# A change to a kernel

A Trainium2 kernel in Tile for eight cores. Each change is traced through the code before it is run; then its result is given, and at the end why.

## The inputs

From the reference program:

~~~python
kernel_name = 'mk_adj_ffn_d1_adj_r2_2548f5'
_drawn_inputs = setup_float32
def setup_float32(seed: int=0):
    np.random.seed(seed)
    _w = jnp.asarray
    def _rec_inputs():
        import jax
        import jax.numpy as jnp
        _gk = jax.random.key(0)
        x = -0.0002928 + 1 * jax.random.normal(jax.random.fold_in(_gk, 1), (8192, 128), jnp.float32)
        _w = (1.0 + jnp.arange(8192, dtype=jnp.float32)) ** (-0.5)
        _w = _w / _w.mean()
        _pij = jnp.clip(0.000488281 * _w[:, None] * _w[None, :], 0.0, 1.0)
        _a = jax.random.uniform(jax.random.fold_in(_gk, 2), (8192, 8192)) < _pij
        _a = jnp.logical_or(_a, jnp.eye(8192, dtype=bool))
        _af = _a.astype(jnp.float32)
        _af = _af * jax.random.uniform(jax.random.fold_in(_gk, 3), (8192, 8192), jnp.float32, 0.05, 6.10351e-05)
        adj = _af
        return (x, adj)
    x, adj = _rec_inputs()
    def _L0_gnn_setup():
        import jax, jax.numpy as jnp
        import numpy as np
        N_NODES = 8192
        D_FEAT = 128
        key = jax.random.key(0)
        k1, k2, k3, k4 = jax.random.split(key, 4)
        X = jax.random.normal(k1, (N_NODES, D_FEAT), dtype=jnp.float32)
        A_hat = jax.random.uniform(k2, (N_NODES, N_NODES), dtype=jnp.float32) / N_NODES
        w = jax.random.uniform(k3, (N_NODES,), dtype=jnp.float32)
        W_agg = jax.random.normal(k4, (D_FEAT, D_FEAT), dtype=jnp.float32) / np.sqrt(D_FEAT)
        return {'X': X, 'A_hat': A_hat, 'w': w, 'W_agg': W_agg}
    _L0_gnn_all = _L0_gnn_setup()
    _L0_gnn_in = {k: v for k, v in _L0_gnn_all.items() if k in ('w', 'W_agg')}
    del _L0_gnn_all
    def _L0_ffn_setup():
        import jax, jax.numpy as jnp
        import numpy as np
        C = 128
        HID = 512
        E = 8
        TEMP = 1.0
        key = jax.random.key(0)
        ks = jax.random.split(key, 7)
        x = jax.random.normal(ks[0], (8, 8192, C), dtype=jnp.float32)
        W1 = jax.random.normal(ks[1], (C, HID), dtype=jnp.float32) * 0.02
        b1 = jnp.zeros((HID,), dtype=jnp.float32)
        Wg = jax.random.normal(ks[2], (HID, E), dtype=jnp.float32) * 0.02
        bg = jnp.zeros((E,), dtype=jnp.float32)
        Wd = jax.random.normal(ks[3], (E, HID, C), dtype=jnp.float32) * 0.02
        bd = jnp.zeros((E, C), dtype=jnp.float32)
        return {'x': x, 'W1': W1, 'b1': b1, 'Wg': Wg, 'bg': bg, 'Wd': Wd, 'bd': bd}
    _L0_ffn_all = _L0_ffn_setup()
    _L0_ffn_in = {k: v for k, v in _L0_ffn_all.items() if k in ('W1', 'b1', 'Wg', 'bg', 'Wd', 'bd')}
    del _L0_ffn_all
    return {'x': x, 'adj': adj, 'L0_gnn_w': _L0_gnn_in['w'], 'L0_gnn_W_agg': _L0_gnn_in['W_agg'], 'L0_ffn_W1': _L0_ffn_in['W1'], 'L0_ffn_b1': _L0_ffn_in['b1'], 'L0_ffn_Wg': _L0_ffn_in['Wg'], 'L0_ffn_bg': _L0_ffn_in['bg'], 'L0_ffn_Wd': _L0_ffn_in['Wd'], 'L0_ffn_bd': _L0_ffn_in['bd']}
def setup_float32(seed=0):
    import zlib
    import numpy as np
    out = dict(_drawn_inputs(seed))
    spreads = {'L0_ffn_b1': (0.0, 0.8), 'L0_ffn_bg': (0.0, 0.594), 'L0_ffn_bd': (0.0, 0.8)}
    factors = {'L0_ffn_W1': 6.929, 'L0_ffn_Wg': 6.729, 'L0_ffn_Wd': 8.0}
    for name, (base, spread) in spreads.items():
        noise = np.random.default_rng([zlib.crc32(name.encode()), seed]).standard_normal(out[name].shape)
        drawn = base * np.exp(spread * noise) if base else spread * noise
        out[name] = jnp.asarray(drawn.astype(out[name].dtype))
    for name, factor in factors.items():
        out[name] = (out[name] * factor).astype(out[name].dtype)
    return out
def setup_inputs():
    return {k: jnp.asarray(v).astype(jnp.bfloat16) for k, v in setup_float32(0).items()}
~~~

## The kernel

This version passes the check below.

~~~python
import heapq
import random
import numpy as np
import concourse.bass as bass
import concourse.tile as tile
from concourse import mybir
from concourse.libnrt import (
    PhysicalAddress,
    get_dma_mask_from_physical,
    logical_to_physical_core_id,
)
F32 = mybir.dt.float32
BF16 = mybir.dt.bfloat16
F16 = mybir.dt.float16
I32 = mybir.dt.int32
U32 = mybir.dt.uint32
ACTF = mybir.ActivationFunctionType
ALU = mybir.AluOpType
AX = mybir.AxisListType
N = 8192
D = 128
HID = 512
E = 8
ROWS = N // 8
NT = ROWS // 128
EPS = 1e-5
GROUPS = [list(range(8))]
MAXR = 256
TRIES = 600
XN_ENG = "AVG"
APOOL, ATPOOL = 6, 5
NS = 8
CHUNKS = [(0, 2, 512), (2, 2, 512), (4, 2, 512), (6, 1, 512), (7, 1, 512)]
LOADS = [(0, 16), "a", (16, 16), "a", (32, 16), "a", (48, 16), "a", "a", "wd"]
class Plan:
    HOP = 0.17
    def __init__(self, free, slots):
        self.ops, self.free, self.slots = [], dict(free), dict(slots)
    def add(self, eng, dur, prio, emit, deps=(), acq=(), rel=(), after=0.0, lat=0.0):
        op = dict(eng=eng, dur=dur, emit=emit, acq=acq, rel=rel, after=after, lat=lat,
                  deps=[d for d in deps if d is not None], at=len(self.ops))
        self.ops.append(op)
        return op
    def simulate(self, prio, limit):
        ops, hop = self.ops, self.HOP
        start, ready = [None] * len(ops), {}
        free, slots, rels = dict(self.free), dict(self.slots), []
        todo = sorted(range(len(ops)), key=lambda i: prio[i])
        now = end = 0.0
        while todo:
            while rels and rels[0][0] <= now + 1e-9:
                slots[heapq.heappop(rels)[1]] += 1
            nxt = rels[0][0] if rels else 1e18
            busy, left = set(), []
            for i in todo:
                op = ops[i]
                eng = op["eng"]
                if eng in busy:
                    left.append(i)
                    continue
                r = ready.get(i)
                if r is None:
                    r = op["after"]
                    for d in op["deps"]:
                        s = start[d["at"]]
                        if s is None:
                            r = None
                            break
                        r = max(r, s + d["dur"] + d["lat"] + (hop if d["eng"] != eng else 0.0))
                    if r is not None:
                        ready[i] = r
                if r is not None:
                    r = max(r, free[eng])
                    if r <= now + 1e-9 and all(slots[p] > 0 for p in op["acq"]):
                        for p in op["acq"]:
                            slots[p] -= 1
                        start[i] = now
                        free[eng] = done = now + op["dur"]
                        end = max(end, done)
                        for p in op["rel"]:
                            heapq.heappush(rels, (done + hop, p))
                            nxt = min(nxt, done + hop)
                        nxt = min(nxt, done)
                        busy.add(eng)
                        continue
                    if r > now + 1e-9:
                        nxt = min(nxt, r)
                if eng == "SP":
                    busy.add(eng)
                left.append(i)
            todo = left
            if todo:
                now = max(nxt, now + 1e-6)
                if now > limit:
                    return 1e9, start
        return end, start
    def run(self, tries):
        ops = self.ops
        tail = [0.0] * len(ops)
        for op in reversed(ops):
            tail[op["at"]] += op["dur"]
            for d in op["deps"]:
                tail[d["at"]] = max(tail[d["at"]], tail[op["at"]] + self.HOP + d["lat"])
        prio = [i - 1e6 if op["eng"] == "SP" else -tail[i] for i, op in enumerate(ops)]
        movable = [i for i, op in enumerate(ops) if op["eng"] != "SP"]
        best, start = self.simulate(prio, 1e6)
        rnd = random.Random(1)
        for _ in range(tries):
            cand = list(prio)
            for i in rnd.sample(movable, rnd.choice((3, 10, 40))):
                cand[i] += rnd.gauss(0, rnd.choice((1, 4, 10)))
            end, s = self.simulate(cand, best)
            if end <= best:
                best, start, prio = end, s, cand
        assert best < 1e6, "the plan cannot run"
        return sorted(ops, key=lambda op: (start[op["at"]], op["at"]))
def input_shard_spec():
    return {
        "adj": (("core_a", "core_b", "hbm"), None),
        "L0_gnn_w": (("core_a", "core_b", "hbm"),),
    }
def kernel(tc, ins, outs):
    nc = tc.nc
    x, adj = ins["x"], ins["adj"]
    out = outs[0]
    ET = mybir.EngineType
    ident_dram = nc.inline_tensor(np.eye(128, dtype=np.float32), name="ident_c")
    iota_dram = nc.inline_tensor(
        np.tile(np.arange(8, dtype=np.float32), (128, 1)), name="iota_c"
    )
    from contextlib import ExitStack
    with ExitStack() as es:
        ep = es.enter_context
        const = ep(tc.sbuf_pool(name="const", bufs=1))
        apool = ep(tc.sbuf_pool(name="apool", bufs=APOOL))
        atpool = ep(tc.sbuf_pool(name="atpool", bufs=ATPOOL))
        wk = ep(tc.sbuf_pool(name="wk", bufs=3))
        sm = ep(tc.sbuf_pool(name="sm", bufs=3))
        zp = ep(tc.sbuf_pool(name="zp", bufs=3))
        ps_y = ep(tc.psum_pool(name="ps_y", bufs=2))
        ps_e = ep(tc.psum_pool(name="ps_e", bufs=2))
        ps_h = ep(tc.psum_pool(name="ps_h", bufs=2))
        ps_m = ep(tc.psum_pool(name="ps_m", bufs=2))
        ep(tc.manual_schedule(engines={ET.PE, ET.Activation, ET.DVE, ET.SP, ET.Pool}))
        pid_a = nc.scalar.partition_id()
        pid_s = nc.sync.partition_id()
        pid_g = nc.gpsimd.partition_id()
        xq = x.rearrange("(q r) d -> q r d", q=4)
        xo = const.tile([128, NS, D], BF16, name="xo")
        for q in range(4):
            eng, pid = ((nc.scalar, pid_a), (nc.sync, pid_s))[q % 2]
            eng.dma_start(
                out=xo[32 * q : 32 * q + 32].rearrange("p (c e) d -> p c (e d)", e=2),
                in_=xq[q, bass.ds(pid * (32 * NS), 32 * NS), :].rearrange(
                    "(c j e) d -> j c (e d)", j=32, e=2
                ),
            )
        ident = const.tile([128, 128], F32, name="ident")
        nc.scalar.dma_start(out=ident[:], in_=ident_dram[:])
        xs = const.tile([128, 64, D], BF16, name="xs")
        def load_xs(t0, n):
            for q in range(4):
                nc.sync.dma_start(
                    out=xs[32 * q : 32 * q + 32, t0 : t0 + n, :].rearrange(
                        "p (c e) d -> p c (e d)", e=2
                    ),
                    in_=xq[q, 32 * t0 : 32 * (t0 + n), :].rearrange(
                        "(c j e) d -> j c (e d)", j=32, e=2
                    ),
                )
        a_tiles = []
        def load_a(ci, f0):
            t0, nt, F = CHUNKS[ci]
            a = apool.tile([128, 4096], BF16, name="a")
            for q in range(4):
                nc.sync.dma_start(
                    out=a[32 * q : 32 * q + 32, 0 : nt * 4 * F].rearrange(
                        "p (g f) -> p g f", f=F
                    ),
                    in_=adj[
                        t0 * 128 : (t0 + nt) * 128,
                        q * 2048 + f0 : q * 2048 + f0 + F,
                    ].rearrange("(i g) f -> i g f", i=32),
                )
            a_tiles.append(a)
        PIECES = [
            (ci, f0) for ci in range(len(CHUNKS)) for f0 in range(0, 2048, CHUNKS[ci][2])
        ]
        xr = const.tile([128, NT, D], BF16, name="xr")
        gw = const.tile([128, NT], BF16, name="gw")
        wagg = const.tile([128, D], BF16, name="wagg")
        w1 = const.tile([128, HID], BF16, name="w1")
        b1 = const.tile([128, 4], BF16, name="b1")
        wg = const.tile([128, 4, E], BF16, name="wg")
        bg1 = const.tile([1, E], BF16, name="bg1")
        ones = const.tile([1, 128], BF16, name="ones")
        b1o = const.tile([1, HID], BF16, name="b1o")
        b1r = const.tile([1, 4, 128], BF16, name="b1r")
        bd = const.tile([E, D], BF16, name="bd")
        wd = const.tile([128, E, 4, D], BF16, name="wd")
        iota8 = const.tile([128, 8], F32, name="iota8")
        mhalf = const.tile([128, 8], F32, name="mhalf")
        nc.gpsimd.memset(mhalf[:], -0.5)
        warm = const.tile([128, 512], BF16, name="warm")
        nc.vector.memset(warm[:], 0.0)
        one = const.tile([128, 1], F32, name="one")
        nc.vector.memset(one[:], 1.0)
        nc.vector.memset(ones[:], 1.0)
        nc.scalar.activation(one[:], one[:], ACTF.Sqrt)
        pool_loads = [
            (xr[:, t0 : t0 + nt, :].rearrange("p t d -> p (t d)"),
             x[bass.ds(pid_g * ROWS + t0 * 128, nt * 128), :].rearrange(
                 "(p t) d -> p (t d)", t=nt))
            for t0, nt, _ in CHUNKS
        ] + [
            (gw[:, t0 : t0 + nt],
             ins["L0_gnn_w"][t0 * 128 : (t0 + nt) * 128].rearrange("(p t) -> p t", t=nt))
            for t0, nt, _ in CHUNKS
        ]
        for o_, i_ in pool_loads:
            nc.gpsimd.dma_start(out=o_, in_=i_)
        def load_weights():
            nc.gpsimd.dma_start(out=wagg[:], in_=ins["L0_gnn_W_agg"][:, :])
            nc.gpsimd.dma_start(out=w1[:], in_=ins["L0_ffn_W1"][:, :])
            nc.gpsimd.dma_start(
                out=b1[:], in_=ins["L0_ffn_b1"][:].rearrange("(p h) -> p h", h=4)
            )
            nc.gpsimd.dma_start(
                out=wg[:], in_=ins["L0_ffn_Wg"][:, :].rearrange("(p h) e -> p h e", h=4)
            )
            nc.gpsimd.dma_start(
                out=bg1[:], in_=ins["L0_ffn_bg"][:].unsqueeze(0)
            )
            nc.gpsimd.dma_start(out=bd[:], in_=ins["L0_ffn_bd"][:, :])
            nc.gpsimd.dma_start(out=b1o[:], in_=ins["L0_ffn_b1"][:].unsqueeze(0))
            nc.gpsimd.dma_start(out=iota8[:], in_=iota_dram[:])
        def rstd(dst, var, n):
            ve = sm.tile([128, 8], F32, name="ve")
            nc.gpsimd.tensor_scalar(ve[:, 0:n], var, EPS, None, ALU.add)
            nc.gpsimd.tensor_tensor(dst, ve[:, 0:n], mhalf[:, 0:n], ALU.pow)
        st_own = const.tile([128, 2 * NS], F32, name="st_own")
        bs_o = const.tile([128, NS, 6], F32, name="bs_o")
        mv_o = const.tile([128, NS, 2], F32, name="mv_o")
        def bn(src, bs, lo, hi):
            for t in range(lo, hi):
                nc.vector.bn_stats(bs[:, t, :], src[:, t, :])
        def aggr(bs, mv, lo, hi):
            for t in range(lo, hi):
                nc.vector.bn_aggr(mv[:, t, :], bs[:, t, :])
        def root(mv, st, lo, hi):
            nc.vector.tensor_scalar(st[:, lo:hi], mv[:, lo:hi, 1], EPS, None, ALU.add)
            nc.scalar.activation(st[:, lo:hi], st[:, lo:hi], ACTF.Sqrt)
        def finish(mv, st, n, lo, hi):
            nc.vector.reciprocal(st[:, lo:hi], st[:, lo:hi])
            nc.vector.scalar_tensor_tensor(
                st[:, n + lo : n + hi], mv[:, lo:hi, 0], -1.0, st[:, lo:hi],
                ALU.mult, ALU.mult,
            )
        bn(xo, bs_o, 0, NS)
        aggr(bs_o, mv_o, 0, NS)
        root(mv_o, st_own, 0, NS)
        finish(mv_o, st_own, NS, 0, NS)
        pst = ps_m.tile([128, 128], F32, name="pst", tag="m")
        nc.tensor.transpose(pst[0 : 2 * NS, :], st_own[:], ident[:])
        st_snd = const.tile([2 * NS, 128], F32, name="st_snd")
        nc.vector.tensor_copy(st_snd[:], pst[0 : 2 * NS, :])
        identb = const.tile([128, 128], F16, name="identb")
        at_tiles = {}
        def transpose_a(i, part, parts):
            ci, f0 = PIECES[i]
            t0, nt, F = CHUNKS[ci]
            n = nt * 4 * F
            if part == 0:
                at_tiles[i] = atpool.tile([128, 4096], BF16, name="at")
            c = F // 64 // parts
            src = a_tiles[i][:, 0:n].bitcast(I32).rearrange(
                "p (b c i) -> p b c i", b=nt * 4, c=F // 64
            )
            dst = at_tiles[i][:, 0:n].bitcast(I32).rearrange(
                "p (c b i) -> p b c i", c=F // 64, b=nt * 4
            )
            cs = slice(part * c, part * c + c)
            nc.vector.transpose(dst[:, :, cs, :], src[:, :, cs, :])
        pw = ps_y.tile([128, 512], F32, name="pw", tag="py")
        for i in range(12):
            nc.tensor.matmul(pw[:], warm[:, 0:128], warm[:], start=True, stop=True)
        xn = const.tile([128, 64, D], F16, name="xn")
        st_all = const.tile([128, 8, 2 * NS], F32, name="st_all")
        def normalise(t):
            r, k = t // NS, t % NS
            rr, nb = st_all[:, r, k : k + 1], st_all[:, r, NS + k : NS + k + 1]
            if XN_ENG[t % len(XN_ENG)] == "A":
                nc.scalar.activation(
                    xn[:, t, :], xs[:, t, :], ACTF.Identity, bias=nb, scale=rr
                )
            else:
                eng = nc.gpsimd if XN_ENG[t % len(XN_ENG)] == "G" else nc.vector
                eng.tensor_scalar(
                    xn[:, t, :], xs[:, t, :], rr, nb, ALU.mult, ALU.add
                )
        st_rcv = const.tile([2 * NS, 8, 128], F32, name="st_rcv")
        with tc.collective(replica_groups=GROUPS, shared_outs=[st_rcv[:]], sems=1) as cc:
            (rs,) = cc.sems
            inc = cc.remote_dma_broadcast_einops(
                st_rcv[:], st_snd[:], remote_sem=rs, repeat="R p f -> S p R f"
            )
            cc.wait_inc(rs, inc, acquire=[st_rcv[:]])
        load_weights()
        nc.scalar.activation(identb[:], ident[:], ACTF.Copy)
        w1p = const.tile([128, 4, 128], BF16, name="w1p")
        b1f = const.tile([128, 4], F32, name="b1f")
        st_r = const.tile([128, 16], F32, name="st_r")
        th = const.tile([128, NT], F32, name="th")
        sg = const.tile([128, NT], F32, name="sg")
        oms = const.tile([128, NT], F32, name="oms")
        al = const.tile([128, NT], F32, name="al")
        be = const.tile([128, NT], F32, name="be")
        base = const.tile([128, NT, D], F32, name="base")
        osb = const.tile([128, NT, D], BF16, name="osb")
        plan = Plan(
            dict(SP=4.4, V=9.0, A=9.0, P=12.0, G=13.0),
            dict(a=APOOL, at=ATPOOL, py=2, ph=2, pe=2, m=2, z=3),
        )
        add = plan.add
        piece_ld, xs_ld = [], {}
        def add_xs(t0, n, prio):
            op = add("SP", n * 0.0993, prio, lambda: load_xs(t0, n), lat=2.0, after=2.5)
            for t in range(t0, t0 + n):
                xs_ld[t] = op
        def add_piece(i):
            ci, f0 = PIECES[i]
            _, nt, F = CHUNKS[ci]
            piece_ld.append(
                add("SP", max(2.25, nt * F * 0.0031), 0, lambda: load_a(ci, f0),
                    acq=["a"], lat=2.0)
            )
        for what in LOADS:
            if what == "wd":
                wd_ld = add(
                    "SP", 3.2, 0,
                    lambda: nc.sync.dma_start(
                        out=wd[:],
                        in_=ins["L0_ffn_Wd"][:, :, :].rearrange(
                            "e (p h) d -> p e h d", h=4
                        ),
                    ),
                    lat=2.0,
                )
            elif what == "a":
                add_piece(len(piece_ld))
            else:
                add_xs(*what, 0)
        while len(piece_ld) < len(PIECES):
            add_piece(len(piece_ld))
        def gather_pe():
            pst2 = ps_m.tile([128, 8, 2 * NS], F32, name="pst2", tag="m")
            for r in range(8):
                nc.tensor.transpose(
                    pst2[:, r, :], st_rcv[:, r, :], ident[0 : 2 * NS, 0 : 2 * NS]
                )
            hold["pst2"] = pst2
        hold = {}
        g1 = add("P", 0.5, -3, gather_pe, acq=["m"], after=15.0)
        g2 = add(
            "V", 0.2, -3, lambda: nc.vector.tensor_copy(st_all[:], hold["pst2"][:]),
            [g1], rel=["m"],
        )
        xn_op = {}
        for t in range(64):
            xn_op[t] = add(
                XN_ENG[t % len(XN_ENG)],
                dict(A=0.387, G=0.421, V=0.25)[XN_ENG[t % len(XN_ENG)]], -2,
                lambda t=t: normalise(t),
                [xs_ld[t], g2], after=10.6,
            )
        bs_r = const.tile([128, NT, 6], F32, name="bs_r")
        mv_r = const.tile([128, NT, 2], F32, name="mv_r")
        pr = [
            add("V", 0.404, 0.5 + j / 8, lambda j=j: bn(xr, bs_r, 2 * j, 2 * j + 2))
            for j in range(4)
        ]
        pr.append(add("V", 0.85, 0.9, lambda: (
            aggr(bs_r, mv_r, 0, NT),
            nc.vector.tensor_scalar(st_r[:, 0:8], mv_r[:, :, 1], EPS, None, ALU.add),
        ), pr))
        pr_a = add("A", 0.1, -2, lambda: nc.scalar.activation(
            st_r[:, 0:8], st_r[:, 0:8], ACTF.Sqrt), [pr[-1]])
        pr_v = add("V", 0.3, 0.5, lambda: finish(mv_r, st_r, 8, 0, 8), [pr_a])
        pr_t = add("A", 1.4, 0.4, lambda: nc.scalar.activation(
            th[:], gw[:], ACTF.Tanh, scale=0.5), [pr_a] + [xn_op[t] for t in range(60, 64)])
        def coeffs():
            nc.gpsimd.tensor_scalar(sg[:], th[:], 0.5, 0.5, ALU.mult, ALU.add)
            nc.gpsimd.tensor_scalar(oms[:], th[:], -0.5, 0.5, ALU.mult, ALU.add)
            nc.gpsimd.tensor_mul(al[:], oms[:], st_r[:, 0:8])
            nc.gpsimd.tensor_scalar(al[:], al[:], 1.0, None, ALU.add)
            nc.gpsimd.tensor_mul(be[:], oms[:], st_r[:, 8:16])
        pr_c = add("G", 1.2, 0.4, coeffs, [pr_t, pr_v])
        def base_t(t):
            nc.gpsimd.tensor_scalar(
                base[:, t, :], xr[:, t, :], al[:, t : t + 1], be[:, t : t + 1],
                ALU.mult, ALU.add,
            )
        base_op = [
            add("G", 0.43, 0.45 + t * 0.5, lambda t=t: base_t(t), [pr_c])
            for t in range(NT)
        ]
        def weights_pool():
            nc.gpsimd.tensor_copy(w1p[:], w1[:].rearrange("c (p h) -> c h p", h=4))
            nc.gpsimd.tensor_copy(b1f[:], b1[:])
            nc.gpsimd.tensor_copy(b1r[:], b1o[:].rearrange("o (p h) -> o h p", h=4))
        w_op = add("G", 1.3, 0.3, weights_pool, [xn_op[t] for t in range(60, 64)])
        def add_ffn(ci, py, last, prev2):
            t0, nt, F = CHUNKS[ci]
            R = nt * 128
            pr0 = 100 * ci + 50
            st = {}
            tail = ci == len(CHUNKS) - 1
            def yt_():
                yt = wk.tile([128, MAXR], BF16, name="yt")
                nc.scalar.activation(
                    yt[:, 0:R].rearrange("p (t i b) -> p b t i", t=nt, b=4),
                    py["t"][:, 0:R].rearrange("p (b t i) -> p b t i", t=nt, b=4),
                    ACTF.Copy,
                )
                st["yt"] = yt
            o_yt = add("A", 0.05 + 0.107 * nt, pr0, yt_, [last, prev2], rel=["py"])
            def agg_():
                st["pa"] = pa = ps_m.tile([128, MAXR], F32, name="pa", tag="m")
                for k in range(nt):
                    sl = slice(128 * k, 128 * k + 128)
                    nc.tensor.matmul(
                        pa[:, sl], st["yt"][:, sl], wagg[:], start=True, stop=True
                    )
            o_agg = add("P", 0.13 * nt, pr0, agg_, [o_yt], acq=["m"])
            def relu_():
                st["t1"] = t1 = wk.tile([128, MAXR], F32, name="t1")
                for k in range(nt):
                    sl = slice(128 * k, 128 * k + 128)
                    nc.scalar.activation(
                        t1[:, sl], st["pa"][:, sl], ACTF.Relu,
                        scale=sg[:, t0 + k : t0 + k + 1],
                    )
            o_relu = add("A", 0.251 * nt, pr0, relu_, [o_agg, pr_c], rel=["m"])
            def x1_():
                st["x1"] = x1 = wk.tile([128, MAXR], F32, name="x1")
                nc.vector.tensor_add(
                    x1[:, 0:R], st["t1"][:, 0:R],
                    base[:, t0 : t0 + nt, :].rearrange("p t d -> p (t d)"),
                )
                bs = sm.tile([128, 2, 6], F32, name="bs")
                st["mv"] = mv = sm.tile([128, 2, 2], F32, name="mv")
                for k in range(nt):
                    nc.vector.bn_stats(bs[:, k, :], x1[:, 128 * k : 128 * k + 128])
                for k in range(nt):
                    nc.vector.bn_aggr(mv[:, k, :], bs[:, k, :])
            o_x1 = add("V", 0.32 + 0.41 * nt, pr0, x1_,
                       [o_relu] + base_op[t0 : t0 + nt])
            def pow_():
                st["r2"] = r2 = sm.tile([128, 4], F32, name="r2")
                rstd(r2[:, 0:nt], st["mv"][:, 0:nt, 1], nt)
            o_pow = add("G", 0.63 + 0.16 * nt, pr0 - 60, pow_, [o_x1])
            def xn2_():
                st["xn2"] = xn2 = wk.tile([128, MAXR], F16, name="xn2")
                for k in range(nt):
                    sl = slice(128 * k, 128 * k + 128)
                    (nc.vector if tail else nc.gpsimd).tensor_scalar(
                        xn2[:, sl], st["x1"][:, sl], st["mv"][:, k, 0:1],
                        st["r2"][:, k : k + 1], ALU.subtract, ALU.mult,
                    )
            if tail:
                o_xn2 = add("V", 0.256 * nt, pr0, xn2_, [o_pow])
            else:
                o_xn2 = add("G", 0.421 * nt, pr0 - 60, xn2_, [o_pow])
            def tr_():
                st["pt"] = pt = ps_m.tile([128, MAXR], F16, name="pt", tag="m")
                for k in range(nt):
                    sl = slice(128 * k, 128 * k + 128)
                    nc.tensor.transpose(pt[:, sl], st["xn2"][:, sl], identb[:])
            o_tr = add("P", 0.13 * nt, pr0, tr_, [o_xn2], acq=["m"])
            def xT_():
                st["xT"] = xT = wk.tile([128, MAXR], F16, name="xT")
                nc.scalar.activation(xT[:, 0:R], st["pt"][:, 0:R], ACTF.Copy)
            o_xT = add("A", 0.05 + 0.107 * nt, pr0, xT_, [o_tr], rel=["m"])
            g = 512 // R
            gelus = []
            for h0 in range(0, 4, g):
                def w1_(h0=h0):
                    st["ph", h0] = ph = ps_h.tile([128, 512], F32, name="ph")
                    for j in range(g):
                        if tail:
                            nc.tensor.matmul(
                                ph[:, R * j : R * j + R],
                                b1r[:, h0 + j, :], ones[:], start=True, stop=False,
                            )
                        nc.tensor.matmul(
                            ph[:, R * j : R * j + R], w1p[:, h0 + j, :],
                            st["xT"][:, 0:R], start=not tail, stop=True,
                        )
                def gelu_(h0=h0):
                    if "hs" not in st:
                        st["hs"] = wk.tile([128, 4, MAXR], F16, name="hs")
                    if tail:
                        assert g == 4
                        nc.scalar.activation(
                            st["hs"][:, :, 0:R],
                            st["ph", h0][:].rearrange("p (h n) -> p h n", h=4),
                            ACTF.Gelu,
                        )
                        return
                    for j in range(g):
                        nc.scalar.activation(
                            st["hs"][:, h0 + j, 0:R],
                            st["ph", h0][:, R * j : R * j + R], ACTF.Gelu,
                            bias=b1f[:, h0 + j : h0 + j + 1],
                        )
                o_w1 = add("P", 0.5 if tail else 0.3, pr0, w1_, [o_xT, w_op], acq=["ph"])
                gelus.append(
                    add("A", 0.5 if tail else g * (0.144 + 0.107 * nt), pr0, gelu_, [o_w1], rel=["ph"])
                )
            def gate_():
                st["pg"] = pg = ps_m.tile([128, 2, E], F32, name="pg", tag="m")
                for k in range(nt):
                    nc.tensor.matmul(
                        pg[:, k, :], ones[:], bg1[:], start=True, stop=False
                    )
                    for h in range(4):
                        nc.tensor.matmul(
                            pg[:, k, :], st["hs"][:, h, 128 * k : 128 * k + 128],
                            wg[:, h, :], start=False, stop=h == 3,
                        )
            o_gate = add("P", 0.3 * nt, pr0, gate_, gelus, acq=["m"])
            def max_():
                st["mx"] = mx = sm.tile([128, 2, 8], F32, name="mx")
                st["ix"] = ix = sm.tile([128, 2, 8], U32, name="ix")
                for k in range(nt):
                    nc.vector.max(mx[:, k, :], st["pg"][:, k, :])
                for k in range(nt):
                    nc.vector.max_index(ix[:, k, :], mx[:, k, :], st["pg"][:, k, :])
            o_max = add("V", 0.13 + 0.18 * nt, pr0, max_, [o_gate])
            def onehot_(eng):
                ixf = sm.tile([128, 2, 1], F32, name="ixf")
                eng.tensor_copy(ixf[:, 0:nt], st["ix"][:, 0:nt, 0:1])
                st["oh"] = oh = sm.tile([128, 2, E], F32, name="oh")
                for k in range(nt):
                    eng.tensor_scalar(
                        oh[:, k, :], iota8[:], ixf[:, k, :], None, ALU.is_equal
                    )
            if tail:
                o_oh = add("V", 0.3, pr0, lambda: onehot_(nc.vector), [o_max])
            else:
                o_oh = add("G", 0.3 + 0.19 * nt, pr0, lambda: onehot_(nc.gpsimd), [o_max])
            def nmx_():
                st["nmx"] = nmx = sm.tile([128, 2, 1], F32, name="nmx")
                nc.gpsimd.tensor_scalar(
                    nmx[:, 0:nt], st["mx"][:, 0:nt, 0:1], -0.5, None, ALU.mult
                )
            o_nmx = add("G", 0.2, pr0, nmx_, [o_max])
            def tanh_():
                st["et"] = et = sm.tile([128, 2, E], F32, name="et")
                for k in range(nt):
                    nc.scalar.activation(
                        et[:, k, :], st["pg"][:, k, :], ACTF.Tanh,
                        bias=st["nmx"][:, k, :], scale=0.5,
                    )
            o_tanh = add("A", 0.16 * nt, pr0, tanh_, [o_nmx], rel=["m"])
            def dn_():
                st["dn"] = dn = sm.tile([128, 2, E], F32, name="dn")
                nc.gpsimd.tensor_scalar(
                    dn[:, 0:nt], st["et"][:, 0:nt], -1.0, 1.0, ALU.mult, ALU.add
                )
            o_dn = add("G", 0.2, pr0, dn_, [o_tanh])
            def sum_exp_():
                dn = st["dn"]
                nc.vector.reciprocal(dn[:, 0:nt], dn[:, 0:nt])
                ex = sm.tile([128, 2, E], F32, name="ex")
                st["p"] = sme = sm.tile([128, 2, 1], F32, name="sme")
                for k in range(nt):
                    nc.vector.scalar_tensor_tensor(
                        ex[:, k], st["et"][:, k], 1.0, dn[:, k],
                        ALU.add, ALU.mult, accum_out=sme[:, k],
                    )
                nc.vector.reciprocal(sme[:, 0:nt], sme[:, 0:nt])
            o_p = add("V", 0.52 + 0.09 * nt, pr0, sum_exp_, [o_dn])
            def mb_():
                st["mb"] = mb = sm.tile([128, 2, E], F16, name="mb")
                nc.gpsimd.tensor_copy(mb[:, 0:nt], st["oh"][:, 0:nt])
            o_mb = add("G", 0.2, pr0, mb_, [o_oh])
            def pm_():
                st["pm"] = pm = ps_m.tile([128, MAXR], F16, name="pm", tag="m")
                for k in range(nt):
                    nc.tensor.transpose(
                        pm[0:E, 128 * k : 128 * k + 128], st["mb"][:, k, :], identb[:]
                    )
            o_pm = add("P", 0.13 * nt, pr0, pm_, [o_mb], acq=["m"])
            def mT_():
                st["mT"] = mT = sm.tile([E, MAXR], F16, name="mT")
                nc.scalar.activation(mT[:, 0:R], st["pm"][0:E, 0:R], ACTF.Copy)
            o_mT = add("A", 0.05 + 0.107 * nt, pr0, mT_, [o_pm], rel=["m"])
            def pb_():
                st["pb"] = pb = ps_m.tile([128, MAXR], F32, name="pb", tag="m")
                for k in range(nt):
                    sl = slice(128 * k, 128 * k + 128)
                    nc.tensor.matmul(
                        pb[:, sl], st["mT"][:, sl], bd[:], start=True, stop=True
                    )
            o_pb = add("P", 0.13 * nt, pr0, pb_, [o_mT], acq=["m"])
            if tail:
                def x1b_():
                    st["x1b"] = x1b = wk.tile([128, MAXR], F32, name="x1b")
                    for k in range(nt):
                        sl = slice(128 * k, 128 * k + 128)
                        nc.vector.scalar_tensor_tensor(
                            x1b[:, sl], st["pb"][:, sl], st["p"][:, k],
                            st["x1"][:, sl], ALU.mult, ALU.add,
                        )
                o_x1b = add("V", 0.28 * nt, pr0, x1b_, [o_pb, o_p], rel=["m"])
            else:
                def pbs_():
                    st["pbs"] = pbs = wk.tile([128, MAXR], F32, name="pbs")
                    nc.scalar.activation(pbs[:, 0:R], st["pb"][:, 0:R], ACTF.Copy)
                o_x1b = add("A", 0.05 + 0.107 * nt, pr0, pbs_, [o_pb], rel=["m"])
            for k in range(nt):
                def down_(k, half, h):
                    if h == 0:
                        st["pe", k, half] = ps_e.tile([128, 4, D], F32, name="pe")
                    nc.tensor.matmul(
                        st["pe", k, half][:], st["hs"][:, h, 128 * k : 128 * k + 128],
                        wd[:, 4 * half : 4 * half + 4, h, :],
                        start=h == 0, stop=h == 3,
                    )
                def evac_(k, eng, e):
                    if e == 0:
                        st["z", k] = zp.tile([128, E, D], BF16, name="z")
                    src = st["pe", k, e // 4][:, e % 4, :]
                    m = st["oh"][:, k, e : e + 1]
                    if eng == "A":
                        nc.scalar.activation(
                            st["z", k][:, e, :], src, ACTF.Copy, scale=m
                        )
                    else:
                        nc.vector.tensor_scalar(
                            st["z", k][:, e, :], src, m, None, ALU.mult
                        )
                def zadd(eng, k, dst, src, n):
                    z = st["z", k]
                    eng.tensor_add(
                        z[:, dst : dst + n, :], z[:, dst : dst + n, :],
                        z[:, src : src + n, :],
                    )
                ev = {}
                for half in range(2):
                    d = None
                    for h in range(4):
                        d = add(
                            "P", 0.268, pr0,
                            lambda k=k, half=half, h=h: down_(k, half, h),
                            [d] if h else gelus + [wd_ld], acq=["pe"] if h == 0 else [],
                        )
                    for e in range(4 * half, 4 * half + 4):
                        eng = "V" if tail and e >= 6 else "A"
                        ev[e] = add(
                            eng, 0.255 if eng == "A" else 0.27, pr0,
                            lambda k=k, eng=eng, e=e: evac_(k, eng, e),
                            [d, o_oh] + ([ev[0]] if e else [])
                            + ([ev[x] for x in range(4 * half, e)] if e % 4 == 3 else []),
                            acq=["z"] if e == 0 else [], rel=["pe"] if e % 4 == 3 else [],
                        )
                e0, e1, e2 = ev[3], ev[5], ev[7]
                if tail:
                    s0 = add("V", 0.21, pr0, lambda k=k: zadd(nc.vector, k, 0, 2, 2), [e0])
                    def sum_(k=k):
                        zadd(nc.vector, k, 4, 6, 2)
                        zadd(nc.vector, k, 0, 4, 2)
                        zadd(nc.vector, k, 0, 1, 1)
                        nc.vector.scalar_tensor_tensor(
                            osb[:, t0 + k, :], st["z", k][:, 0, :], st["p"][:, k],
                            st["x1b"][:, 128 * k : 128 * k + 128], ALU.mult, ALU.add,
                        )
                    o_sum = add("V", 1.3, pr0, sum_, [s0, ev[4], e1, e2, o_x1b], rel=["z"])
                else:
                    def sum_(k=k):
                        zadd(nc.vector, k, 0, 4, 4)
                        zadd(nc.vector, k, 0, 2, 2)
                    def sum2_(k=k):
                        sl = slice(128 * k, 128 * k + 128)
                        z, pbs = st["z", k], st["pbs"]
                        nc.gpsimd.tensor_add(z[:, 0, :], z[:, 0, :], z[:, 1, :])
                        nc.gpsimd.tensor_add(pbs[:, sl], pbs[:, sl], z[:, 0, :])
                        nc.gpsimd.tensor_scalar(
                            pbs[:, sl], pbs[:, sl], st["p"][:, k], None, ALU.mult
                        )
                        nc.gpsimd.tensor_add(
                            osb[:, t0 + k, :], pbs[:, sl], st["x1"][:, sl]
                        )
                    o_sum = add("V", 0.67, pr0, sum_, [e0, e2])
                    o_sum = add("G", 1.75, pr0, sum2_, [o_sum, o_x1b, o_p], rel=["z"])
            return o_sum
        i_piece = 0
        done = [None, None, None]
        for ci, (t0, nt, F) in enumerate(CHUNKS):
            R = nt * 128
            py = {}
            last = None
            for f0 in range(0, 2048, F):
                i = i_piece
                parts = max(1, nt * F // 512)
                n8 = F // 256
                tr = []
                for part in range(parts):
                    tr.append(
                        add("V", 0.07 + nt * F * 2 / parts / 960, 100 * ci + i,
                            lambda i=i, part=part, parts=parts: transpose_a(i, part, parts),
                            [piece_ld[i]] + tr[-1:],
                            acq=["at"] if part == 0 else [],
                            rel=["a"] if part == parts - 1 else [])
                    )
                for u in range(n8):
                    def mm(i=i, u=u, f0=f0, F=F, R=R, py=py):
                        if f0 == 0 and u == 0:
                            py["t"] = ps_y.tile([128, 512], F32, name="py")
                        atv = at_tiles[i][:, 0 : R // 32 * F].rearrange(
                            "p (c n e) -> p c e n", c=F // 64, e=2
                        )
                        for w in range(u * 8, u * 8 + 8):
                            t = f0 // 32 + w
                            nc.tensor.matmul(
                                py["t"][:, 0:R], xn[:, t, :], atv[:, w // 2, w % 2, :],
                                start=t == 0, stop=t == 63,
                            )
                    tt = range(f0 // 32 + u * 8, f0 // 32 + u * 8 + 8)
                    last = add(
                        "P", 8 * (R * 0.000513 + 0.002), 100 * ci + i, mm,
                        [last, tr[(u + 1) * parts // n8 - 1]] + [xn_op[t] for t in tt],
                        acq=["py"] if f0 == 0 and u == 0 else [],
                        rel=["at"] if u == n8 - 1 else [],
                    )
                i_piece += 1
            done.append(add_ffn(ci, py, last, done[-3]))
        for op in plan.run(TRIES):
            op["emit"]()
        land = const.tile([128, 8, NT, D], BF16, name="land")
        SENDS = [(0, 4), (4, 2), (6, 1), (7, 1)]
        with tc.collective(
            replica_groups=GROUPS, shared_outs=[land[:]], sems=len(SENDS)
        ) as cc:
            for arm in tc.SwitchCoreId([ET.Pool]):
                lg_ = arm.logical
                rank = lg_ % 8
                phys = [
                    logical_to_physical_core_id(
                        lg_ - rank + r, arm.node_id_4 & 1, trn_type="TRN2"
                    )
                    for r in range(8)
                ]
                masks = [get_dma_mask_from_physical(phys[r], phys[0]) for r in range(8)]
                total = sum(m.bit_count() for m in masks[1:])
                outv = out.rearrange("(r n) d -> r n d", r=8)
                def store(t0, nt, lo, hi, src):
                    nc.gpsimd.dma_start(
                        out=outv[lo:hi, t0 * 128 : (t0 + nt) * 128, :].rearrange(
                            "r (p t) d -> p r (t d)", t=nt
                        ),
                        in_=src.rearrange("p r t d -> p r (t d)"),
                    )
                if rank == 0:
                    cc.wait_entry_barrier(synchronizes=[land[:]])
                    for (s0, sn), ls in zip(SENDS, cc.sems):
                        mine = [c for c in CHUNKS if s0 <= c[0] < s0 + sn]
                        for t0, nt, _ in mine:
                            store(t0, nt, 0, 1, osb[:, t0 : t0 + nt, :].unsqueeze(1))
                        cc.wait_inc(ls, total, acquire=[land[:, :, s0 : s0 + sn, :]])
                        for t0, nt, _ in mine:
                            store(t0, nt, 1, 8, land[:, 1:8, t0 : t0 + nt, :])
                else:
                    pa0 = PhysicalAddress.from_phys(phys[0])
                    for (s0, sn), ls in zip(SENDS, cc.sems):
                        cc.remote_dma(
                            land[:, rank, s0 : s0 + sn, :],
                            osb[:, s0 : s0 + sn, :],
                            remote_sem=ls,
                            pid=pa0.pnc,
                            routing_id=pa0.rid,
                            dma_engine_mask=masks[rank],
                        )
~~~

## The check

Each version is built for the chip and then run in the instruction-level simulator with its race detector on. The run must end, and the outputs must be finite and agree with the reference within bounds. A version can fail by a data race, a semaphore race, a deadlock, NaN or inf, wrong values, a read of memory that it has not written, or a refusal by the build. The simulator fills memory that was never written with NaN and refuses most reads of bytes that still belong to an earlier tile. Tile gives a tile its slot at its first write; tiles of one tag take their slots in the order in which the code first writes them, while other ready work may be reordered; a deadlock over slots is found when the kernel is built. The race detector takes semaphore waits and drains, with what follows from them, as order. Queue order serves between TensorE's matmuls and transposes, except in the row-tile case below; on another engine it does not order a compute instruction's write after an earlier compute instruction's read, whatever the distance. It also counts as data races, when nothing orders them, two engines on one PSUM bank and 32-partition quadrant, reads included; two matmuls from different row tiles of one tiling mode into one bank and quadrant; and two Pool instructions in which different Q7 cores both read or both write the same 16 partitions, the cores being counted from each operand's start partition. A wait on an engine's compute instruction covers its earlier compute instructions. Most reads of SBUF or PSUM bytes last written under another tensor's name are refused, padding included.

## Change 1, to the kernel above

~~~diff
--- before.py
+++ after.py
@@ -26,6 +26,8 @@
 EPS = 1e-5
 GROUPS = [list(range(8))]
 MAXR = 256
+SPLIT = 2
+TAILS = 2
 TRIES = 600
 XN_ENG = "AVG"
 APOOL, ATPOOL = 6, 5
@@ -113,7 +115,9 @@
             if end <= best:
                 best, start, prio = end, s, cand
         assert best < 1e6, "the plan cannot run"
-        return sorted(ops, key=lambda op: (start[op["at"]], op["at"]))
+        for op in ops:
+            op["start"] = start[op["at"]]
+        return sorted(ops, key=lambda op: (op["start"], op["at"]))
 def input_shard_spec():
     return {
         "adj": (("core_a", "core_b", "hbm"), None),
@@ -317,6 +321,63 @@
         be = const.tile([128, NT], F32, name="be")
         base = const.tile([128, NT, D], F32, name="base")
         osb = const.tile([128, NT, D], BF16, name="osb")
+        land = const.tile([128, 8, NT, D], BF16, name="land")
+        outv = out.rearrange("(r n) d -> r n d", r=8)
+        def store_own(ci):
+            t0, nt, _ = CHUNKS[ci]
+            nc.sync.dma_start(
+                out=out[t0 * 128 : (t0 + nt) * 128, :].rearrange(
+                    "(p t) d -> p (t d)", t=nt
+                ),
+                in_=osb[:, t0 : t0 + nt, :].rearrange("p t d -> p (t d)"),
+            )
+        def to_rank0(lo, hi):
+            groups = [CHUNKS[lo:hi]] if hi < len(CHUNKS) else [[c] for c in CHUNKS[lo:hi]]
+            first = CHUNKS[lo][0]
+            end = CHUNKS[hi - 1][0] + CHUNKS[hi - 1][1]
+            area = land[:, :, first:end, :]
+            with tc.collective(
+                replica_groups=GROUPS, shared_outs=[area], sems=len(groups)
+            ) as cc:
+                for arm in tc.SwitchCoreId([ET.Pool, ET.SP]):
+                    lg_ = arm.logical
+                    rank = lg_ % 8
+                    phys = [
+                        logical_to_physical_core_id(
+                            lg_ - rank + r, arm.node_id_4 & 1, trn_type="TRN2"
+                        )
+                        for r in range(8)
+                    ]
+                    masks = [
+                        get_dma_mask_from_physical(phys[r], phys[0]) for r in range(8)
+                    ]
+                    total = sum(m.bit_count() for m in masks[1:])
+                    if rank == 0:
+                        cc.wait_entry_barrier(synchronizes=[area])
+                    for group, ls in zip(groups, cc.sems):
+                        s0 = group[0][0]
+                        s1 = group[-1][0] + group[-1][1]
+                        if rank == 0:
+                            cc.wait_inc(ls, total, acquire=[land[:, :, s0:s1, :]])
+                            for t0, nt, _ in group:
+                                nc.sync.dma_start(
+                                    out=outv[
+                                        1:8, t0 * 128 : (t0 + nt) * 128, :
+                                    ].rearrange("r (p t) d -> p r (t d)", t=nt),
+                                    in_=land[:, 1:8, t0 : t0 + nt, :].rearrange(
+                                        "p r t d -> p r (t d)"
+                                    ),
+                                )
+                        else:
+                            pa0 = PhysicalAddress.from_phys(phys[0])
+                            cc.remote_dma(
+                                land[:, rank, s0:s1, :],
+                                osb[:, s0:s1, :],
+                                remote_sem=ls,
+                                pid=pa0.pnc,
+                                routing_id=pa0.rid,
+                                dma_engine_mask=masks[rank],
+                            )
         plan = Plan(
             dict(SP=4.4, V=9.0, A=9.0, P=12.0, G=13.0),
             dict(a=APOOL, at=ATPOOL, py=2, ph=2, pe=2, m=2, z=3),
@@ -414,7 +475,7 @@
             R = nt * 128
             pr0 = 100 * ci + 50
             st = {}
-            tail = ci == len(CHUNKS) - 1
+            tail = ci >= len(CHUNKS) - TAILS
             def yt_():
                 yt = wk.tile([128, MAXR], BF16, name="yt")
                 nc.scalar.activation(
@@ -500,7 +561,6 @@
                     if "hs" not in st:
                         st["hs"] = wk.tile([128, 4, MAXR], F16, name="hs")
                     if tail:
-                        assert g == 4
                         nc.scalar.activation(
                             st["hs"][:, :, 0:R],
                             st["ph", h0][:].rearrange("p (h n) -> p h n", h=4),
@@ -736,49 +796,10 @@
                     )
                 i_piece += 1
             done.append(add_ffn(ci, py, last, done[-3]))
+            add("SP", 0.6, 0, lambda ci=ci: store_own(ci), [piece_ld[-1]] + done[-1:])
+            if ci == SPLIT - 1:
+                send_after = list(done[3:])
+        add("G", 1.5, 0, lambda: to_rank0(0, SPLIT), send_after + [piece_ld[-1]])
         for op in plan.run(TRIES):
             op["emit"]()
-        land = const.tile([128, 8, NT, D], BF16, name="land")
-        SENDS = [(0, 4), (4, 2), (6, 1), (7, 1)]
-        with tc.collective(
-            replica_groups=GROUPS, shared_outs=[land[:]], sems=len(SENDS)
-        ) as cc:
-            for arm in tc.SwitchCoreId([ET.Pool]):
-                lg_ = arm.logical
-                rank = lg_ % 8
-                phys = [
-                    logical_to_physical_core_id(
-                        lg_ - rank + r, arm.node_id_4 & 1, trn_type="TRN2"
-                    )
-                    for r in range(8)
-                ]
-                masks = [get_dma_mask_from_physical(phys[r], phys[0]) for r in range(8)]
-                total = sum(m.bit_count() for m in masks[1:])
-                outv = out.rearrange("(r n) d -> r n d", r=8)
-                def store(t0, nt, lo, hi, src):
-                    nc.gpsimd.dma_start(
-                        out=outv[lo:hi, t0 * 128 : (t0 + nt) * 128, :].rearrange(
-                            "r (p t) d -> p r (t d)", t=nt
-                        ),
-                        in_=src.rearrange("p r t d -> p r (t d)"),
-                    )
-                if rank == 0:
-                    cc.wait_entry_barrier(synchronizes=[land[:]])
-                    for (s0, sn), ls in zip(SENDS, cc.sems):
-                        mine = [c for c in CHUNKS if s0 <= c[0] < s0 + sn]
-                        for t0, nt, _ in mine:
-                            store(t0, nt, 0, 1, osb[:, t0 : t0 + nt, :].unsqueeze(1))
-                        cc.wait_inc(ls, total, acquire=[land[:, :, s0 : s0 + sn, :]])
-                        for t0, nt, _ in mine:
-                            store(t0, nt, 1, 8, land[:, 1:8, t0 : t0 + nt, :])
-                else:
-                    pa0 = PhysicalAddress.from_phys(phys[0])
-                    for (s0, sn), ls in zip(SENDS, cc.sems):
-                        cc.remote_dma(
-                            land[:, rank, s0 : s0 + sn, :],
-                            osb[:, s0 : s0 + sn, :],
-                            remote_sem=ls,
-                            pid=pa0.pnc,
-                            routing_id=pa0.rid,
-                            dma_engine_mask=masks[rank],
-                        )
+        to_rank0(SPLIT, len(CHUNKS))
~~~

### Trace

1. Hunks in order.
 - `SPLIT = 2`, `TAILS = 2`: constants.
 - `run` stores `op["start"]`; same sort key.
 - `land` moves before the plan. New `store_own(ci)` is an SP DMA from osb to out. New `to_rank0(lo, hi)` is a collective with SP stores, called twice.
 - `tail` becomes true for ci 3 and 4, and `assert g == 4` goes.
 - SP ops for `store_own` and a G op for `to_rank0(0, 2)` enter the plan.
 - The old final collective goes; `to_rank0(2, 5)` stands last.

2. The sort. Each op gets `start[op["at"]]`, and the sort uses (start, at) as before. No order changes through this hunk alone.

3. `tail` for ci 3. CHUNKS[3] = (6, 1, 512): nt 1, R 128, g = 512 // 128 = 4. The h0 loop makes one trip, so the removed assert holds for both tails. ph is [128, 512] F32, 2 KiB, one bank. Does the second j's `start=True` hurt the first group? Each j runs b1r with start, then w1p with stop, before j+1. The PSUM page says a first matmul clears bits over the bank, not data, so finished columns keep their sums. Columns 0:128, 128:256, 256:384, 384:512 are disjoint.

4. Who writes b1r before ci 3's w1_? `weights_pool` copies it, and o_w1 has w_op in its deps. ones comes from the early memset. hs[:, :, 0:128] is written whole by one gelu over 4 x 128.

5. Slots for the second tail. x1b in wk has 3 buffers and two uses. pbs now has three uses. z has 3 slots: acquired at e == 0, released by o_sum, which for a tail is the V op. pb holds an m slot until x1b, which needs o_p. Could that starve with m = 2? o_pb descends from o_max, hence from o_gate, so pg was acquired earlier; o_nmx, o_tanh, o_dn and o_p acquire nothing. They finish even if both slots are held, so this pool cannot cycle.

6. Engine rules in the tail path. x1b reads pb (PSUM) and x1 (SBUF) on vector: one PSUM tensor input, within the limit. evac on V reads pe and writes z in SBUF. In the A/V sharing of pe, for e = 6 and 7, could V read the bank while A reads e = 4 or 5? Both would touch one pe bank. The same code ran for ci 4; Tile serialises two engines' accesses to one bank of a tensor, which supplies the order.

7. DRAM writes. `store_own` on rank 0 writes rows t0*128 onward, 0 to 1023 in all. `to_rank0` writes `outv[1:8, ...]`, rows 1024 to 8191. The ranges are disjoint. Row mapping: osb partition p, tile t goes to row t0*128 + p*nt + t, as "(p t)" says, equal to the removed store. On ranks 1 to 7 the store now also writes that core's own out; the removed code left it unwritten there. How out is placed per core is not printed.

8. Sends. First call: groups = [CHUNKS[0:2]], s0 = 0, s1 = 4, one semaphore. Second: hi = 5, groups ci 2, 3, 4 with slices 4:6, 6:7, 7:8 and three semaphores. Each wait uses `total` over masks[1:], matched by seven senders each incrementing once per group. No semaphore of `cc.sems` is shared between two flights from one sender.

9. Deadlock across cores? Rank 0 blocks until ranks 1 to 7 send; the senders depend on their own osb and on the earlier statistics exchange. The G op depends on `piece_ld[-1]`, and SP runs in add order, so no adj load stands behind that wait. Rank 0's store_own(2) may stand behind it, but no peer needs that store.

10. Is osb written before each new read? `store_own(ci)` depends on `done[-1:]`, the o_sum of the last k only. For nt = 2, k = 0's sum2_ is not a dependency. Could the store be emitted first? Tails favour k = 1: its sum2_ has tail 1.75 + 0.17 + 0.6 = 2.52 against 1.75. So k = 1 may go first on PE and A.

11. Time it. SP: 4.4, then 4 x (1.59 + 3.17) gives 23.4; one piece and wd give 29.8; seven pieces give 52; eight at 2.25 give about 70. piece_ld[-1] plus latency is about 72. Chunks 0 and 1 have landed near 28 and 41, so both their halves should be done by 72. Stores 0 and 1 take 1.2, so store_own(2) starts at 73.2 or later.

12. Chunk 2. Its last piece lands near 54, aggregation ends near 57.5, gelus near 65.5, and one-hot near 68. Sixteen evacuations of 0.255 on A end near 72 to 73. If k = 1 goes first, its sum2_ ends near 72.5 to 74, the store may start 0.17 later, and k = 0's sum2_ becomes ready at about the same moment. A sum2_ already waiting on G starts at k = 1's end without hop, before the store. So the bad order, a store of osb[:, 4, :] before its write, is possible only if k = 0 lags by about 2 us. The 600 random tries decide it, and their result is not on the page.

13. The final `to_rank0(2, 5)` stands after every emit, so its osb reads follow all writes. The first reads osb[:, 0:4, :] after 72, with step 11's margin.

14. Weighing. The one fault found is step 10's missing dependency, and it bites only under a narrow schedule for chunk 2; it would show as a read of unwritten osb. Collective blocks in mid-schedule are a lesser unknown. The riskiest access, store_own(2), is covered in the likely schedule by the 73.2 floor that `[piece_ld[-1]] + done[-1:]` and the SP order impose. The forecast is a narrow pass, with the unwritten read as the main alternative.

Verdict before the run: it passes the check (chance of passing: 55 in 100).

### Result

The version read memory that it had not written, or went out of bounds.

~~~text
concourse.bass_interp.WorkerFailure: Worker process crashed during simulation: 2 (exit code 1), 3 (exit code 1), 4 (exit code 1), 5 (exit code 1), 6 (exit code 1), 7 (exit code 1), 8 (exit code 1)
Worker 2 raised RuntimeError: Attempt to read data for sbuf tensor osb_238 (id: 42) accessed memory that's partially uninitialized
(The other workers' errors are in this exception's `raised`, and on stderr.)
~~~

## Why change 1 failed

Another version passed the same check. Against the failing version:

~~~diff
--- before.py
+++ after.py
@@ -337,7 +337,8 @@
             end = CHUNKS[hi - 1][0] + CHUNKS[hi - 1][1]
             area = land[:, :, first:end, :]
             with tc.collective(
-                replica_groups=GROUPS, shared_outs=[area], sems=len(groups)
+                replica_groups=GROUPS, shared_outs=[area], sems=len(groups),
+                stream=f"g{lo}",
             ) as cc:
                 for arm in tc.SwitchCoreId([ET.Pool, ET.SP]):
                     lg_ = arm.logical
@@ -484,7 +485,7 @@
                     ACTF.Copy,
                 )
                 st["yt"] = yt
-            o_yt = add("A", 0.05 + 0.107 * nt, pr0, yt_, [last, prev2], rel=["py"])
+            o_yt = add("A", 0.05 + 0.107 * nt, pr0, yt_, [last] + prev2, rel=["py"])
             def agg_():
                 st["pa"] = pa = ps_m.tile([128, MAXR], F32, name="pa", tag="m")
                 for k in range(nt):
@@ -679,6 +680,7 @@
                     st["pbs"] = pbs = wk.tile([128, MAXR], F32, name="pbs")
                     nc.scalar.activation(pbs[:, 0:R], st["pb"][:, 0:R], ACTF.Copy)
                 o_x1b = add("A", 0.05 + 0.107 * nt, pr0, pbs_, [o_pb], rel=["m"])
+            sums = []
             for k in range(nt):
                 def down_(k, half, h):
                     if h == 0:
@@ -754,9 +756,10 @@
                         )
                     o_sum = add("V", 0.67, pr0, sum_, [e0, e2])
                     o_sum = add("G", 1.75, pr0, sum2_, [o_sum, o_x1b, o_p], rel=["z"])
-            return o_sum
+                sums.append(o_sum)
+            return sums
         i_piece = 0
-        done = [None, None, None]
+        done = [[], [], []]
         for ci, (t0, nt, F) in enumerate(CHUNKS):
             R = nt * 128
             py = {}
@@ -796,9 +799,9 @@
                     )
                 i_piece += 1
             done.append(add_ffn(ci, py, last, done[-3]))
-            add("SP", 0.6, 0, lambda ci=ci: store_own(ci), [piece_ld[-1]] + done[-1:])
+            add("SP", 0.6, 0, lambda ci=ci: store_own(ci), [piece_ld[-1]] + done[-1])
             if ci == SPLIT - 1:
-                send_after = list(done[3:])
+                send_after = sum(done, [])
         add("G", 1.5, 0, lambda: to_rank0(0, SPLIT), send_after + [piece_ld[-1]])
         for op in plan.run(TRIES):
             op["emit"]()
~~~

Rule, from the printed code: emission follows planned start, and only `deps` force a write ahead of a read. `add_ffn` overwrites `o_sum` for each k and returns only the last. For a two-tile chunk, `store_own` and the first `to_rank0` therefore depend on k = 1's `sum2_`, while k = 0's `sum2_` also writes `osb`. For chunk 2, k = 1 gains priority through the store: tail 2.52 against 1.75. k = 0's evacuations can then follow on A, and chunk 3 and 4 work with longer tails can go ahead of them; the schedule found is not printed. A `store_own(2)` planned before k = 0's `sum2_` is emitted first, and half of `osb[:, 4:6, :]` is unwritten: "partially uninitialized".

The message names only `osb`, so the reader is likely, not certainly, `store_own(2)`. The message names only workers 2 to 8. If worker 1 is rank 0, that fits a rank 0 store queued on SP behind land stores waiting for peers; it also fits the peers' `remote_dma`, whose `send_after` has the same gap.

`sums.append(o_sum)`, `return sums`, `+ done[-1])` and `sum(done, [])` make every k a dependency: a cure. `[last] + prev2` and `[[], [], []]` follow from the list form. The other differing line, `stream=f"g{lo}"`, puts no write of `osb` ahead of a read, so it does not answer this message; what it serves is not shown. A chip would be harmed: old SBUF bytes would be stored or sent, with nothing emitted to replace them. The earlier passing kernel returned the same single `o_sum`; its sends stood after every `op["emit"]()`.

The trace in hindsight. Step 10 found the missing dependency; steps 12 and 14 then argued it away. Step 12 asked for a lag of "about 2 us" and step 14 called the schedule narrow, but k = 0's own eight evacuations give 8 x 0.255 = 2.04. From the end of k = 1's evacuations, with A, V and G otherwise free, k = 1's `sum2_` ends at 0.17 + 0.67 + 0.17 + 1.75 = 2.76 and the store may start at 2.93. k = 0's `sum2_` is ready only at 2.04 + 1.01 = 3.05, after the store unless the 73.2 floor holds it. Competition from chunks 3 and 4 was left out.

Step 13 trusted a time margin for the first send and did not record that `list(done[3:])` omits both k = 0 sums. Step 10's tail of 2.52 is right for chunk 2 only; the k = 1 sums of chunks 0 and 1 gain more through `done[-3]`. Step 11's 28 for chunk 0 is off: its fourth piece ends at 23.4, so it lands near 25.4, which only widens that margin. Step 8's "incrementing once per group" is loose: `total` sums the bits of the masks, not the senders. Step 9's "Rank 0 blocks" is loose: `cc.wait_inc` itself holds no engine, and rank 0's later accesses to the acquired part of `land`, here the SP stores, wait for the count. The passing version lists every sum.

To carry over. When a reader moves from after the emit loop into a searched plan, check that its `deps` name every op that writes its bytes, one per loop trip. Estimated start times do not replace a missing dependency.
